# First full version of the fused DLRM tower kernel in raw Bass: gather, projection, compression, pairwise products and top MLP across five engines with hand-written semaphores

A Trainium2 kernel in raw Bass, reviewed for correctness before it was run.

## The reference

~~~python
import numpy as np
import jax
import jax.numpy as jnp
def _softmax(x, axis=-1):
    return jax.nn.softmax(x, axis=axis)
def _gelu(x):
    return jax.nn.gelu(x, approximate=True)
def _silu(x):
    return jax.nn.silu(x)
def _sigmoid(x):
    return jax.nn.sigmoid(x)
def _layernorm(x, axis=-1, eps=1e-05):
    m = jnp.mean(x, axis=axis, keepdims=True)
    v = jnp.var(x, axis=axis, keepdims=True)
    return (x - m) / jnp.sqrt(v + eps)
def _scatter_add(tgt, idx, src, axis=0):
    return tgt.at[idx].add(src)
def _segment_sum(src, seg, n):
    return jax.ops.segment_sum(src, seg, n)
kernel_name = 'mk_dlrm_tower_d1_rec_r8_52c200'
def setup_inputs(seed: int=0):
    np.random.seed(seed)
    _w = jnp.asarray
    def _rec_inputs():
        import jax
        import jax.numpy as jnp
        _tk = jax.random.key(seed)
        ids = jnp.stack([jax.random.randint(jax.random.fold_in(_tk, 200 + f), (2048,), 0, v, jnp.int32) for f, v in enumerate([125000, 1000, 1250, 125000, 125000, 1250, 12500, 12500, 1250, 12500, 1250, 12500, 12500, 1000, 12500, 1250, 1000, 12500, 1250, 1250, 1000, 12500, 1250, 1250, 1000, 1250])], axis=1)
        tbl_0 = 0.05 * jax.random.normal(jax.random.fold_in(_tk, 500 + 0), (125000, 64), jnp.float32)
        tbl_1 = 0.05 * jax.random.normal(jax.random.fold_in(_tk, 500 + 1), (1000, 64), jnp.float32)
        tbl_2 = 0.05 * jax.random.normal(jax.random.fold_in(_tk, 500 + 2), (1250, 64), jnp.float32)
        tbl_3 = 0.05 * jax.random.normal(jax.random.fold_in(_tk, 500 + 3), (125000, 64), jnp.float32)
        tbl_4 = 0.05 * jax.random.normal(jax.random.fold_in(_tk, 500 + 4), (125000, 64), jnp.float32)
        tbl_5 = 0.05 * jax.random.normal(jax.random.fold_in(_tk, 500 + 5), (1250, 64), jnp.float32)
        tbl_6 = 0.05 * jax.random.normal(jax.random.fold_in(_tk, 500 + 6), (12500, 64), jnp.float32)
        tbl_7 = 0.05 * jax.random.normal(jax.random.fold_in(_tk, 500 + 7), (12500, 64), jnp.float32)
        tbl_8 = 0.05 * jax.random.normal(jax.random.fold_in(_tk, 500 + 8), (1250, 64), jnp.float32)
        tbl_9 = 0.05 * jax.random.normal(jax.random.fold_in(_tk, 500 + 9), (12500, 64), jnp.float32)
        tbl_10 = 0.05 * jax.random.normal(jax.random.fold_in(_tk, 500 + 10), (1250, 64), jnp.float32)
        tbl_11 = 0.05 * jax.random.normal(jax.random.fold_in(_tk, 500 + 11), (12500, 64), jnp.float32)
        tbl_12 = 0.05 * jax.random.normal(jax.random.fold_in(_tk, 500 + 12), (12500, 64), jnp.float32)
        tbl_13 = 0.05 * jax.random.normal(jax.random.fold_in(_tk, 500 + 13), (1000, 64), jnp.float32)
        tbl_14 = 0.05 * jax.random.normal(jax.random.fold_in(_tk, 500 + 14), (12500, 64), jnp.float32)
        tbl_15 = 0.05 * jax.random.normal(jax.random.fold_in(_tk, 500 + 15), (1250, 64), jnp.float32)
        tbl_16 = 0.05 * jax.random.normal(jax.random.fold_in(_tk, 500 + 16), (1000, 64), jnp.float32)
        tbl_17 = 0.05 * jax.random.normal(jax.random.fold_in(_tk, 500 + 17), (12500, 64), jnp.float32)
        tbl_18 = 0.05 * jax.random.normal(jax.random.fold_in(_tk, 500 + 18), (1250, 64), jnp.float32)
        tbl_19 = 0.05 * jax.random.normal(jax.random.fold_in(_tk, 500 + 19), (1250, 64), jnp.float32)
        tbl_20 = 0.05 * jax.random.normal(jax.random.fold_in(_tk, 500 + 20), (1000, 64), jnp.float32)
        tbl_21 = 0.05 * jax.random.normal(jax.random.fold_in(_tk, 500 + 21), (12500, 64), jnp.float32)
        tbl_22 = 0.05 * jax.random.normal(jax.random.fold_in(_tk, 500 + 22), (1250, 64), jnp.float32)
        tbl_23 = 0.05 * jax.random.normal(jax.random.fold_in(_tk, 500 + 23), (1250, 64), jnp.float32)
        tbl_24 = 0.05 * jax.random.normal(jax.random.fold_in(_tk, 500 + 24), (1000, 64), jnp.float32)
        tbl_25 = 0.05 * jax.random.normal(jax.random.fold_in(_tk, 500 + 25), (1250, 64), jnp.float32)
        _rk = jax.random.fold_in(_tk, 7)
        r_dense_t = 7.22013e-05 + 1.00017 * jax.random.normal(jax.random.fold_in(_rk, 101), (2048, 256), jnp.float32)
        W_top1 = 0.0360844 * jax.random.normal(jax.random.fold_in(_tk, 801), (768, 512), jnp.float32)
        W_top2 = 0.0441942 * jax.random.normal(jax.random.fold_in(_tk, 802), (512, 256), jnp.float32)
        W_top3 = 0.0625 * jax.random.normal(jax.random.fold_in(_tk, 803), (256, 1), jnp.float32)
        b_top1 = jnp.zeros((512,), jnp.float32)
        b_top2 = jnp.zeros((256,), jnp.float32)
        return (r_dense_t, ids, tbl_0, tbl_1, tbl_2, tbl_3, tbl_4, tbl_5, tbl_6, tbl_7, tbl_8, tbl_9, tbl_10, tbl_11, tbl_12, tbl_13, tbl_14, tbl_15, tbl_16, tbl_17, tbl_18, tbl_19, tbl_20, tbl_21, tbl_22, tbl_23, tbl_24, tbl_25, W_top1, b_top1, W_top2, b_top2, W_top3)
    r_dense_t, ids, tbl_0, tbl_1, tbl_2, tbl_3, tbl_4, tbl_5, tbl_6, tbl_7, tbl_8, tbl_9, tbl_10, tbl_11, tbl_12, tbl_13, tbl_14, tbl_15, tbl_16, tbl_17, tbl_18, tbl_19, tbl_20, tbl_21, tbl_22, tbl_23, tbl_24, tbl_25, W_top1, b_top1, W_top2, b_top2, W_top3 = _rec_inputs()
    def _L0_rec_setup():
        import jax, jax.numpy as jnp
        import numpy as np
        EPS = 1e-05
        NI = 33
        TRIL_I, TRIL_J = np.tril_indices(NI, k=-1)
        def layer_norm(x, g, b):
            m = jnp.mean(x, axis=-1, keepdims=True)
            v = jnp.mean(jnp.square(x - m), axis=-1, keepdims=True)
            return (x - m) * jax.lax.rsqrt(v + EPS) * g + b
        key = jax.random.key(seed)
        ks = jax.random.split(key, 8)
        B, D_DENSE, N_SP, D_SP = (4096, 256, 26, 64)
        E, PROJ, MAXD, NFLAT = (128, 32, 512, 528)
        dense_t = jax.random.normal(ks[0], (B, D_DENSE), dtype=jnp.float32)
        sparse_t = jax.random.normal(ks[1], (B, N_SP, D_SP), dtype=jnp.float32)
        Wd = jax.random.normal(ks[2], (E, D_DENSE), dtype=jnp.float32) / np.sqrt(D_DENSE)
        Ws = jax.random.normal(ks[3], (E, D_SP), dtype=jnp.float32) / np.sqrt(D_SP)
        Wsi = jax.random.normal(ks[4], (PROJ, N_SP), dtype=jnp.float32) / np.sqrt(N_SP)
        Wl = jax.random.normal(ks[5], (MAXD, NFLAT), dtype=jnp.float32) / np.sqrt(NFLAT)
        gd = jnp.ones((E,), jnp.float32)
        bd = jnp.zeros((E,), jnp.float32)
        gs = jnp.ones((E,), jnp.float32)
        bs = jnp.zeros((E,), jnp.float32)
        gsi = jnp.ones((PROJ,), jnp.float32)
        bsi = jnp.zeros((PROJ,), jnp.float32)
        gl = jnp.ones((MAXD,), jnp.float32)
        bl = jnp.zeros((MAXD,), jnp.float32)
        return {'dense_t': dense_t, 'sparse_t': sparse_t, 'Wd': Wd, 'gd': gd, 'bd': bd, 'Ws': Ws, 'gs': gs, 'bs': bs, 'Wsi': Wsi, 'gsi': gsi, 'bsi': bsi, 'Wl': Wl, 'gl': gl, 'bl': bl, 'dims_in_use': 384}
    _L0_rec_all = _L0_rec_setup()
    _L0_rec_in = {k: v for k, v in _L0_rec_all.items() if k in ('Wd', 'gd', 'bd', 'Ws', 'gs', 'bs', 'Wsi', 'gsi', 'bsi', 'Wl', 'gl', 'bl')}
    del _L0_rec_all
    return {'r_dense_t': r_dense_t, 'ids': ids, 'tbl_0': tbl_0, 'tbl_1': tbl_1, 'tbl_2': tbl_2, 'tbl_3': tbl_3, 'tbl_4': tbl_4, 'tbl_5': tbl_5, 'tbl_6': tbl_6, 'tbl_7': tbl_7, 'tbl_8': tbl_8, 'tbl_9': tbl_9, 'tbl_10': tbl_10, 'tbl_11': tbl_11, 'tbl_12': tbl_12, 'tbl_13': tbl_13, 'tbl_14': tbl_14, 'tbl_15': tbl_15, 'tbl_16': tbl_16, 'tbl_17': tbl_17, 'tbl_18': tbl_18, 'tbl_19': tbl_19, 'tbl_20': tbl_20, 'tbl_21': tbl_21, 'tbl_22': tbl_22, 'tbl_23': tbl_23, 'tbl_24': tbl_24, 'tbl_25': tbl_25, 'W_top1': W_top1, 'b_top1': b_top1, 'W_top2': W_top2, 'b_top2': b_top2, 'W_top3': W_top3, 'L0_rec_Wd': _L0_rec_in['Wd'], 'L0_rec_gd': _L0_rec_in['gd'], 'L0_rec_bd': _L0_rec_in['bd'], 'L0_rec_Ws': _L0_rec_in['Ws'], 'L0_rec_gs': _L0_rec_in['gs'], 'L0_rec_bs': _L0_rec_in['bs'], 'L0_rec_Wsi': _L0_rec_in['Wsi'], 'L0_rec_gsi': _L0_rec_in['gsi'], 'L0_rec_bsi': _L0_rec_in['bsi'], 'L0_rec_Wl': _L0_rec_in['Wl'], 'L0_rec_gl': _L0_rec_in['gl'], 'L0_rec_bl': _L0_rec_in['bl']}
def reference(r_dense_t, ids, tbl_0, tbl_1, tbl_2, tbl_3, tbl_4, tbl_5, tbl_6, tbl_7, tbl_8, tbl_9, tbl_10, tbl_11, tbl_12, tbl_13, tbl_14, tbl_15, tbl_16, tbl_17, tbl_18, tbl_19, tbl_20, tbl_21, tbl_22, tbl_23, tbl_24, tbl_25, W_top1, b_top1, W_top2, b_top2, W_top3, L0_rec_Wd, L0_rec_gd, L0_rec_bd, L0_rec_Ws, L0_rec_gs, L0_rec_bs, L0_rec_Wsi, L0_rec_gsi, L0_rec_bsi, L0_rec_Wl, L0_rec_gl, L0_rec_bl):
    import jax
    import jax.numpy as jnp
    def _L0_rec_ref(dense_t, sparse_t, Wd, gd, bd, Ws, gs, bs, Wsi, gsi, bsi, Wl, gl, bl, dims_in_use):
        import jax, jax.numpy as jnp
        import numpy as np
        EPS = 1e-05
        NI = 33
        TRIL_I, TRIL_J = np.tril_indices(NI, k=-1)
        def layer_norm(x, g, b):
            m = jnp.mean(x, axis=-1, keepdims=True)
            v = jnp.mean(jnp.square(x - m), axis=-1, keepdims=True)
            return (x - m) * jax.lax.rsqrt(v + EPS) * g + b
        x = layer_norm(dense_t @ Wd.T, gd, bd)
        y = layer_norm(jnp.einsum('bnd,ed->bne', sparse_t, Ws), gs, bs)
        y = jnp.einsum('bne,pn->bep', y, Wsi)
        y = layer_norm(y, gsi, bsi)
        y = jnp.swapaxes(y, 1, 2)
        T = jnp.concatenate([x[:, None, :], y], axis=1)
        Z = jnp.einsum('bnd,bmd->bnm', T, T)
        Zflat = Z[:, TRIL_I, TRIL_J]
        out = layer_norm(Zflat @ Wl.T, gl, bl)
        maxd = out.shape[-1]
        mask = (jnp.arange(maxd) < dims_in_use).astype(out.dtype)
        return out * mask
    e = jnp.stack([tbl_0[ids[:, 0]], tbl_1[ids[:, 1]], tbl_2[ids[:, 2]], tbl_3[ids[:, 3]], tbl_4[ids[:, 4]], tbl_5[ids[:, 5]], tbl_6[ids[:, 6]], tbl_7[ids[:, 7]], tbl_8[ids[:, 8]], tbl_9[ids[:, 9]], tbl_10[ids[:, 10]], tbl_11[ids[:, 11]], tbl_12[ids[:, 12]], tbl_13[ids[:, 13]], tbl_14[ids[:, 14]], tbl_15[ids[:, 15]], tbl_16[ids[:, 16]], tbl_17[ids[:, 17]], tbl_18[ids[:, 18]], tbl_19[ids[:, 19]], tbl_20[ids[:, 20]], tbl_21[ids[:, 21]], tbl_22[ids[:, 22]], tbl_23[ids[:, 23]], tbl_24[ids[:, 24]], tbl_25[ids[:, 25]]], axis=1)
    z = _L0_rec_ref(r_dense_t, e, L0_rec_Wd, L0_rec_gd, L0_rec_bd, L0_rec_Ws, L0_rec_gs, L0_rec_bs, L0_rec_Wsi, L0_rec_gsi, L0_rec_bsi, L0_rec_Wl, L0_rec_gl, L0_rec_bl, 384)
    z = z.reshape(z.shape[0], -1)
    h = jnp.concatenate([z, r_dense_t], axis=1)
    h = jnp.maximum(h @ W_top1 + b_top1, 0.0)
    h = jnp.maximum(h @ W_top2 + b_top2, 0.0)
    y = h @ W_top3
    return y
_drawn_inputs = setup_inputs
def setup_inputs(seed=0):
    import zlib
    import numpy as np
    out = dict(_drawn_inputs(seed))
    spreads = {'b_top1': (0.0, 0.1),
     'b_top2': (0.0, 0.1),
     'L0_rec_gd': (1.0, 0.6),
     'L0_rec_bd': (0.0, 0.8),
     'L0_rec_gs': (1.0, 0.6),
     'L0_rec_bs': (0.0, 0.1),
     'L0_rec_gsi': (1.0, 0.2),
     'L0_rec_bsi': (0.0, 0.1),
     'L0_rec_gl': (1.0, 0.2),
     'L0_rec_bl': (0.0, 0.1)}
    factors = {}
    for name, (base, spread) in spreads.items():
        noise = np.random.default_rng([zlib.crc32(name.encode()), seed]).standard_normal(out[name].shape)
        drawn = base * np.exp(spread * noise) if base else spread * noise
        out[name] = jnp.asarray(drawn.astype(out[name].dtype))
    for name, factor in factors.items():
        out[name] = (out[name] * factor).astype(out[name].dtype)
    return out
~~~

## The kernel

A first version; none has passed the check yet.

The kernel runs the whole recommendation tower on one core. It gathers 26 embeddings per sample, projects and normalises them, compresses them to 32 items, forms pairwise dot products, and feeds the normalised result with the dense features into the top MLP. Layer-norm means are removed by centring the weights once, so only variances are computed at run time. Work on tile t+2 (transpose and project) is interleaved with compress and pair work on tile t through one `ORDER` list shared by the tensor, scalar and vector engines. Credit semaphores let the buffer-reuse waits hold from the first trip.

~~~python
from contextlib import ExitStack
import concourse.bass as bass
from concourse import mybir
P = 128
ALU = mybir.AluOpType
ACT = mybir.ActivationFunctionType
F32 = mybir.dt.float32
AX_X = mybir.AxisListType.X
EPS = 1e-5
CREDIT = {
    "transposed": 8, "emb_t_ready": 1, "projected": 7, "scaled": 2, "compressed": 16, "var_ready": 2,
    "z_read": 2, "paired": 4, "regrouped_act": 2, "regrouped_dve": 2, "top_read": 1,
}
def dlrm_tower(nc: bass.Bass, ids, tables, dense_t, ident, wd_t, ws_t2, wsi_t4, block_mask, first_block, bs_row,
               gs_rows, gsi_rows, bsi_rows, columns, wl_pairs, w_top1, w_top2, out):
    B, N = ids.shape
    D = tables[0].shape[1]
    E = wd_t.shape[1]
    FD = dense_t.shape[0]
    PR = wsi_t4.shape[1]
    JJ, O = wl_pairs.shape[1:]
    H1, H2 = w_top1.shape[1], w_top2.shape[1]
    FC = FD // P
    Q = P // PR
    QN = Q * N
    G = P // Q
    TILES = B // P
    JT = 4
    SUPER = TILES // JT
    SB = JT * P
    UN = 8
    GU = G // UN
    UR = Q * GU
    NPAIR = N // 2
    TP = 4
    TCH = -(-NPAIR // TP)
    PP = 2
    PCH = -(-NPAIR // PP)
    OC = O // P
    ZC = 3
    H1C, H2C = H1 // P, H2 // P
    TOPS = OC + 1 + H1C + H2C + 1
    assert (B, N, D, E, PR, O) == (2048, 26, 64, 128, 32, 512) and JJ * Q == PR
    scratch = [nc.dram_tensor(f"normed_dram{s}", (P * N, E), F32, kind="Internal").ap() for s in range(2)]
    with ExitStack() as ctx:
        def sb(name, shape, dt=F32):
            return ctx.enter_context(nc.sbuf_tensor(name, shape, dt))
        def psum(name, shape):
            return ctx.enter_context(nc.psum_tensor(name, shape, F32))
        def sem(name):
            return ctx.enter_context(nc.semaphore(name))
        ident_sb = sb("ident_sb", [P, P])
        ones = sb("ones", [P, P])
        eps = sb("eps", [P, 1])
        wd = sb("wd", [P, FC, E])
        ws2 = sb("ws2", [P, E])
        ws_block = sb("ws_block", [P, 2 * E])
        wsi4 = sb("wsi4", [QN, PR])
        wsi_c = sb("wsi_c", [QN, Q, PR])
        mask = sb("mask", [QN, Q])
        first = sb("first", [QN, 1])
        wsi_block = sb("wsi_block", [QN + 1, P])
        sum_row = sb("sum_row", [1, P])
        gs_b = sb("gs_b", [P, E])
        gsi_b = sb("gsi_b", [P, PR])
        bsi_b = sb("bsi_b", [P, PR])
        cols = sb("cols", [P, columns.shape[1]])
        wl = sb("wl", [P, JJ, O])
        w1 = sb("w1", [P, ZC + FC, H1])
        w2 = sb("w2", [P, H1C, H2])
        dense = sb("dense", [P, FC, B])
        x_all = sb("x_all", [P, B])
        means = sb("means", [P, FC + 2 + JJ])
        at = 0
        col = {}
        for name, k in (("gd", 1), ("bd", 1), ("gl", OC), ("bl", OC), ("b1", H1C), ("b2", H2C), ("w3", H2C)):
            col[name] = [cols[:, at + c:at + c + 1] for c in range(k)]
            at += k
        idx = [sb(f"idx{s}", [P, N], ids.dtype) for s in range(2)]
        emb = [sb(f"emb{s}", [P, N * D]) for s in range(2)]
        emb_t = [sb(f"emb_t{s}", [P, TP * P]) for s in range(2)]
        junk = sb("junk", [P, E])
        proj_ss = [sb(f"proj_ss{s}", [P, 2 * PP]) for s in range(2)]
        proj_sd = [sb(f"proj_sd{s}", [P, 2 * PP]) for s in range(2)]
        proj_rs = [sb(f"proj_rs{s}", [P, 2 * PP]) for s in range(2)]
        normed = [sb(f"normed{s}", [P, N, E]) for s in range(2)]
        by_group = [sb(f"by_group{s}", [QN + 1, G, E]) for s in range(2)]
        z_sq = [sb(f"z_sq{s}", [P, UR, PR]) for s in range(2)]
        z_var = [sb(f"z_var{s}", [P, UR]) for s in range(2)]
        z_sd = [sb(f"z_sd{s}", [P, UR]) for s in range(2)]
        z_rs = [sb(f"z_rs{s}", [P, UR]) for s in range(2)]
        z_n = [sb(f"z_n{s}", [P, UR, PR]) for s in range(2)]
        z_g = [sb(f"z_g{s}", [P, UR, PR]) for s in range(2)]
        items = [sb(f"items{s}", [P, UR, PR + 1]) for s in range(4)]
        pairs = sb("pairs", [P, JJ, SB])
        pair_c = sb("pair_c", [P, OC, SB])
        pair_sq = sb("pair_sq", [P, OC, SB])
        wide_sd = sb("wide_sd", [P, SB])
        wide_rs = sb("wide_rs", [P, SB])
        hidden0 = sb("hidden0", [P, ZC, SB])
        hidden1 = pair_sq
        hidden2 = pair_c
        y_row = sb("y_row", [1, B])
        emb_t_ps = psum("emb_t_ps", [P, TP * P])
        proj_ps = [psum(f"proj_ps{s}", [P, 2 * PP * E]) for s in range(2)]
        z_ps = [psum(f"z_ps{s}", [P, UR, PR]) for s in range(2)]
        gram_ps = [psum(f"gram_ps{s}", [P, G // 2, PR]) for s in range(2)]
        top_ps = psum("top_ps", [P, SB])
        top_bank = [top_ps[:, :]] + [g[:, :, :].rearrange("p a b -> p (a b)") for g in gram_ps]
        weights_in = sem("weights_in")
        late_in = sem("late_in")
        bias_row_in = sem("bias_row_in")
        consts_set = sem("consts_set")
        prep_done = sem("prep_done")
        prep_read = sem("prep_read")
        centred = sem("centred")
        x_scaled = sem("x_scaled")
        ids_in = [sem(f"ids_in{s}") for s in range(2)]
        gathered = [sem(f"gathered{s}") for s in range(2)]
        stored = [sem(f"stored{s}") for s in range(2)]
        loaded = [sem(f"loaded{s}") for s in range(2)]
        transposed = sem("transposed")
        emb_t_ready = sem("emb_t_ready")
        projected = sem("projected")
        proj_sq = sem("proj_sq")
        proj_std = sem("proj_std")
        proj_rstd = sem("proj_rstd")
        scaled = sem("scaled")
        compressed = sem("compressed")
        squared = sem("squared")
        var_ready = sem("var_ready")
        z_std = sem("z_std")
        z_rstd = sem("z_rstd")
        z_read = sem("z_read")
        z_scaled = sem("z_scaled")
        items_ready = sem("items_ready")
        paired = sem("paired")
        regrouped_act = sem("regrouped_act")
        regrouped_dve = sem("regrouped_dve")
        top_done = sem("top_done")
        top_read = sem("top_read")
        hidden0_step = sem("hidden0_step")
        pool_turn = sem("pool_turn")
        y_out = sem("y_out")
        C = CREDIT
        block = ctx.enter_context(nc.Block())
        @block.sync
        def _(sp):
            ids_v = ids.rearrange("(t p) n -> t p n", p=P)
            def load_ids(t, s):
                sp.dma_start(idx[s][:, :], ids_v[bass.ds(t, 1), :, :].rearrange("a p n -> (a p) n")).then_inc(ids_in[s], 16)
            load_ids(0, 0)
            load_ids(1, 1)
            for s in range(2):
                sp.sem_inc(stored[s], 16)
            sp.dma_start(ws2[:, :], ws_t2).then_inc(weights_in, 16)
            sp.dma_start(ident_sb[:, :], ident).then_inc(weights_in, 16)
            sp.dma_start(wd[:, :, :], wd_t.rearrange("(c p) e -> p c e", p=P)).then_inc(weights_in, 16)
            sp.dma_start(wsi4[:, :], wsi_t4).then_inc(weights_in, 16)
            sp.dma_start(mask[:, :], block_mask).then_inc(weights_in, 16)
            sp.dma_start(first[:, :], first_block).then_inc(weights_in, 16)
            sp.dma_start(gs_b[:, :], gs_rows).then_inc(weights_in, 16)
            sp.dma_start(gsi_b[:, :], gsi_rows).then_inc(weights_in, 16)
            sp.dma_start(bsi_b[:, :], bsi_rows).then_inc(weights_in, 16)
            sp.dma_start(cols[:, :], columns).then_inc(weights_in, 16)
            sp.dma_start(dense[:, :, :], dense_t.rearrange("(c p) b -> p c b", p=P)).then_inc(weights_in, 16)
            for s in range(2):
                sp.dma_start(by_group[s][QN:QN + 1, :, :], bs_row.rearrange("(a g) e -> a g e", a=1)).then_inc(bias_row_in, 16)
            sp.dma_start(wl[:, :, :], wl_pairs).then_inc(late_in, 16)
            sp.dma_start(w1[:, 0:ZC, :], w_top1[0:ZC * P, :].rearrange("(c p) h -> p c h", p=P)).then_inc(late_in, 16)
            sp.dma_start(w1[:, ZC:ZC + FC, :], w_top1[O:O + FD, :].rearrange("(c p) h -> p c h", p=P)).then_inc(late_in, 16)
            sp.dma_start(w2[:, :, :], w_top2.rearrange("(c p) h -> p c h", p=P)).then_inc(late_in, 16)
            sp.wait_ge(prep_read, 1)
            sp.dma_start(wsi_block[QN:QN + 1, :], sum_row[0:1, :]).then_inc(bias_row_in, 16)
            def tile(i, j, more):
                t, s, k = JT * i + j, j % 2, 2 * i + j // 2
                if more:
                    sp.wait_ge(gathered[s], 16 * N * (k + 1))
                    load_ids(t + 2, s)
                sp.wait_ge(scaled, C["scaled"] + PCH * (t + 1))
                sp.dma_start(scratch[s].rearrange("(p n) e -> p (n e)", n=N),
                             normed[s][:, :, :].rearrange("p n e -> p (n e)")).then_inc(stored[s], 16)
                sp.wait_ge(stored[s], 16 * (k + 2))
                sp.wait_ge(compressed, C["compressed"] + UN * (t - 1))
                sp.dma_start(by_group[s][0:QN, :, :],
                             scratch[s].rearrange("(g r) e -> r g e", r=QN)).then_inc(loaded[s], 16)
            with sp.Fori(0, SUPER - 1) as i:
                for j in range(JT):
                    tile(i, j, True)
            for j in range(JT):
                tile(SUPER - 1, j, j < 2)
        @block.gpsimd
        def _(pool):
            with pool.Fori(0, SUPER) as i:
                for j in range(JT):
                    t, s, k = JT * i + j, j % 2, 2 * i + j // 2
                    pool.wait_ge(ids_in[s], 16 * (k + 1))
                    pool.wait_ge(transposed, C["transposed"] + TCH * (t - 1))
                    pool.sem_inc(pool_turn, 1)
                    for n in range(N):
                        pool.indirect_dma_start(
                            emb[s][:, D * n:D * (n + 1)], None, tables[n][:, :],
                            bass.IndirectOffsetOnAxis(ap=idx[s][:, n:n + 1], axis=0)).then_inc(gathered[s], 16)
        ORDER = [("z", 0), ("t", 0), ("z", 1), ("p", 0), ("p", 1), ("t", 1), ("g", 0), ("z", 2), ("p", 2),
                 ("g", 1), ("z", 3), ("p", 3), ("t", 2), ("g", 2), ("z", 4), ("p", 4), ("g", 3), ("z", 5),
                 ("t", 3), ("g", 4), ("z", 6), ("g", 5), ("z", 7), ("p", 5), ("g", 6), ("p", 6), ("g", 7)]
        AHEAD = [x for x in ORDER if x[0] in "tp"]
        def pairs_in(chunk, size):
            return min(size, NPAIR - chunk * size)
        def regroup_block(j, h, q, jg):
            dst = pairs[PR * jg:PR * (jg + 1), :, P * j + P // 2 * h + q:P * j + P // 2 * (h + 1):Q]
            src = gram_ps[h][PR * q:PR * (q + 1), :, JJ * jg:JJ * (jg + 1)].rearrange("p g j -> p j g")
            return dst, src
        @block.tensor
        def _(pe):
            for name, s in (("transposed", transposed), ("projected", projected), ("compressed", compressed),
                            ("paired", paired)):
                pe.sem_inc(s, C[name])
            def transpose(t, j, c):
                if c == 0:
                    pe.wait_ge(gathered[j % 2], 8 * N * (t - j % 2) + 16 * N)
                pe.wait_ge(emb_t_ready, C["emb_t_ready"] + TCH * t + c)
                for a in range(pairs_in(c, TP)):
                    at = 2 * D * (TP * c + a)
                    last = pe.transpose(emb_t_ps[:, P * a:P * (a + 1)], emb[j % 2][:, at:at + 2 * D], ident_sb[:, :])
                last.then_inc(transposed, 1)
            def project(t, j, c):
                if c % 2 == 0:
                    pe.wait_ge(emb_t_ready, C["emb_t_ready"] + TCH * t + c // 2 + 1)
                pe.wait_ge(scaled, PCH * t + c + 1)
                for a in range(pairs_in(c, PP)):
                    at = P * (PP * (c % 2) + a)
                    last = pe.matmul(proj_ps[(j + c) % 2][:, 2 * E * a:2 * E * (a + 1)], emb_t[c // 2 % 2][:, at:at + P],
                                     ws_block[:, :], start=True, stop=True)
                last.then_inc(projected, 1)
            def compress(t, j, k, m):
                if m == 0:
                    pe.wait_ge(loaded[j % 2], 16 * (k + 1))
                pe.wait_ge(z_read, UN * t + m + 1)
                for a in range(GU):
                    last = pe.matmul(z_ps[m % 2][:, Q * a:Q * (a + 1), :], by_group[j % 2][:, GU * m + a, :],
                                     wsi_block[:, :], start=True, stop=True)
                last.then_inc(compressed, 1)
            def pair(t, m):
                h = m // (UN // 2)
                if m % (UN // 2) == 0:
                    pe.wait_ge(regrouped_act, 2 * t + h + 1)
                    pe.wait_ge(regrouped_dve, 2 * t + h + 1)
                pe.wait_ge(items_ready, UN * t + m + 1)
                it = items[m % 4]
                for a in range(GU):
                    g = GU * (m % (UN // 2)) + a
                    for q in range(Q):
                        r = Q * a + q
                        last = pe.matmul(gram_ps[h][PR * q:PR * (q + 1), g, :], it[:, r, 1:PR + 1], it[:, r, 0:PR],
                                         start=True, stop=True)
                last.then_inc(paired, 1)
            def ahead(t, j):
                for kind, c in AHEAD:
                    transpose(t, j, c) if kind == "t" else project(t, j, c)
            pe.wait_ge(consts_set, 4)
            pe.matmul(top_ps[0:1, 0:P], first[:, :], wsi_c[:, :, :].rearrange("r q p -> r (q p)"),
                      start=True, stop=True).then_inc(prep_done, 1)
            ahead(0, 0)
            ahead(1, 1)
            for blk in range(SUPER):
                pe.wait_ge(prep_read, 2 * blk + 1)
                for c in range(FC):
                    last = pe.matmul(top_ps[:, :], wd[:, c, :], dense[:, c, SB * blk:SB * (blk + 1)],
                                     start=c == 0, stop=c == FC - 1)
                last.then_inc(prep_done, 1)
                pe.wait_ge(prep_read, 2 * blk + 2)
                pe.matmul(top_ps[:, :], ones[:, :], pair_sq[:, 0, :], start=True, stop=True).then_inc(prep_done, 1)
            pe.wait_ge(bias_row_in, 48)
            pe.wait_ge(prep_read, 2 * SUPER + 1)
            def tile(i, j, more):
                t, k = JT * i + j, 2 * i + j // 2
                for kind, c in ORDER:
                    if kind == "z":
                        compress(t, j, k, c)
                    elif kind == "g":
                        pair(t, c)
                    elif more and kind == "t":
                        transpose(t + 2, j, c)
                    elif more and kind == "p":
                        project(t + 2, j, c)
            def top(i):
                def begin(k):
                    if k >= 3:
                        pe.wait_ge(top_read, C["top_read"] + TOPS * i + k - 2)
                    return top_bank[k % 3]
                for oc in range(OC):
                    if oc == 0:
                        pe.wait_ge(regrouped_act, C["regrouped_act"] + 2 * JT * (i + 1))
                        pe.wait_ge(regrouped_dve, C["regrouped_dve"] + 2 * JT * (i + 1))
                    dst = begin(oc)
                    for jj in range(JJ):
                        last = pe.matmul(dst, wl[:, jj, P * oc:P * (oc + 1)], pairs[:, jj, :],
                                         start=jj == 0, stop=jj == JJ - 1)
                    last.then_inc(top_done, 1)
                dst = begin(OC)
                pe.wait_ge(top_read, C["top_read"] + TOPS * i + OC)
                for oc in range(OC):
                    last = pe.matmul(dst, ones[:, :], pair_sq[:, oc, :], start=oc == 0, stop=oc == OC - 1)
                last.then_inc(top_done, 1)
                for h in range(H1C):
                    dst = begin(OC + 1 + h)
                    for c in range(FC):
                        pe.matmul(dst, w1[:, ZC + c, P * h:P * (h + 1)], dense[:, c, bass.ds(SB * i, SB)],
                                  start=c == 0, stop=False)
                    for c in range(ZC):
                        if h == 0 and c == 0:
                            pe.wait_ge(hidden0_step, 3 * (i + 1))
                        last = pe.matmul(dst, w1[:, c, P * h:P * (h + 1)], hidden0[:, c, :], start=False, stop=c == ZC - 1)
                    last.then_inc(top_done, 1)
                for h in range(H2C):
                    dst = begin(OC + 1 + H1C + h)
                    pe.wait_ge(top_read, C["top_read"] + TOPS * i + OC + 1 + H1C)
                    for c in range(H1C):
                        last = pe.matmul(dst, w2[:, c, P * h:P * (h + 1)], hidden1[:, c, :],
                                         start=c == 0, stop=c == H1C - 1)
                    last.then_inc(top_done, 1)
                dst = begin(TOPS - 1)
                pe.wait_ge(top_read, C["top_read"] + TOPS * i + TOPS - 1)
                for c in range(H2C):
                    last = pe.matmul(dst[0:1, :], col["w3"][c], hidden2[:, c, :], start=c == 0, stop=c == H2C - 1)
                last.then_inc(top_done, 1)
                pe.wait_ge(top_read, C["top_read"] + TOPS * (i + 1))
            pe.wait_ge(late_in, 64)
            pe.wait_ge(consts_set, 6)
            with pe.Fori(0, SUPER - 1) as i:
                for j in range(JT):
                    tile(i, j, True)
                top(i)
            for j in range(JT):
                tile(SUPER - 1, j, j < 2)
            top(SUPER - 1)
        @block.scalar
        def _(act):
            for name, s in (("emb_t_ready", emb_t_ready), ("regrouped_act", regrouped_act), ("top_read", top_read)):
                act.sem_inc(s, C[name])
            def copy_emb_t(t, c):
                act.wait_ge(transposed, C["transposed"] + TCH * t + c + 1)
                before = PCH * t + (2 * c - 2 if c >= 2 else c - 1)
                act.wait_ge(projected, C["projected"] + before)
                w = P * pairs_in(c, TP)
                act.activation(emb_t[c % 2][:, 0:w], emb_t_ps[:, 0:w], ACT.Copy).then_inc(emb_t_ready, 1)
            def square_proj(t, j, c):
                act.wait_ge(projected, C["projected"] + PCH * t + c + 1)
                s = (j + c) % 2
                for a in range(2 * pairs_in(c, PP)):
                    last = act.activation(junk[:, :], proj_ps[s][:, E * a:E * (a + 1)], ACT.Square,
                                          accum_out=proj_ss[s][:, a:a + 1])
                last.then_inc(proj_sq, 1)
            def std_proj(t, j, c):
                s, w = (j + c) % 2, 2 * pairs_in(c, PP)
                act.wait_ge(proj_sq, PCH * t + c + 1)
                act.activation(proj_sd[s][:, 0:w], proj_ss[s][:, 0:w], ACT.Sqrt, bias=eps[:, :],
                               scale=1.0 / E).then_inc(proj_std, 1)
            def square_z(t, m):
                act.wait_ge(compressed, C["compressed"] + UN * t + m + 1)
                act.wait_ge(var_ready, UN * t + m + 1)
                act.activation(z_sq[m % 2][:, :, :], z_ps[m % 2][:, :, :], ACT.Square).then_inc(squared, 1)
            def std_z(t, m):
                act.wait_ge(var_ready, C["var_ready"] + UN * t + m + 1)
                act.activation(z_sd[m % 2][:, :], z_var[m % 2][:, :], ACT.Sqrt, bias=eps[:, :],
                               scale=1.0 / PR).then_inc(z_std, 1)
            def regroup(t, j, h):
                act.wait_ge(paired, C["paired"] + UN * t + UN // 2 * (h + 1))
                last = None
                for q in range(Q):
                    for jg in range(0, 2):
                        last = act.activation(*regroup_block(j, h, q, jg), ACT.Copy)
                last.then_inc(regrouped_act, 1)
            def ahead(t, j):
                waiting = None
                for kind, c in AHEAD:
                    if kind == "t":
                        copy_emb_t(t, c)
                    else:
                        square_proj(t, j, c)
                        std_proj(t, j, c)
            act.wait_ge(consts_set, 3)
            act.wait_ge(prep_done, 1)
            act.activation(sum_row[:, :], top_ps[0:1, 0:P], ACT.Copy).then_inc(prep_read, 1)
            ahead(0, 0)
            ahead(1, 1)
            for blk in range(SUPER):
                act.wait_ge(prep_done, 2 * blk + 2)
                if blk >= 1:
                    act.wait_ge(x_scaled, 4 * blk)
                act.activation(pair_c[:, 0, :], top_ps[:, :], ACT.Copy)
                act.activation(pair_sq[:, 0, :], top_ps[:, :], ACT.Square).then_inc(prep_read, 1)
                act.wait_ge(prep_done, 2 * blk + 3)
                act.activation(wide_sd[:, :], top_ps[:, :], ACT.Sqrt, bias=eps[:, :], scale=1.0 / E).then_inc(prep_read, 1)
            def tile(i, j, more):
                t = JT * i + j
                for kind, c in ORDER:
                    if kind == "z":
                        square_z(t, c)
                        std_z(t, c)
                    elif kind == "g":
                        if c % (UN // 2) == UN // 2 - 1:
                            regroup(t, j, c // (UN // 2))
                    elif more and kind == "t":
                        copy_emb_t(t + 2, c)
                    elif more and kind == "p":
                        square_proj(t + 2, j, c)
                        std_proj(t + 2, j, c)
            def top(i):
                def ready(k):
                    act.wait_ge(top_done, TOPS * i + k + 1)
                    return top_bank[k % 3]
                for oc in range(OC):
                    src = ready(oc)
                    act.activation(pair_c[:, oc, :], src, ACT.Copy)
                    act.activation(pair_sq[:, oc, :], src, ACT.Square).then_inc(top_read, 1)
                act.activation(wide_sd[:, :], ready(OC), ACT.Sqrt, bias=eps[:, :], scale=1.0 / O).then_inc(top_read, 1)
                for h in range(H1C):
                    act.activation(hidden1[:, h, :], ready(OC + 1 + h), ACT.Relu, bias=col["b1"][h]).then_inc(top_read, 1)
                for h in range(H2C):
                    act.activation(hidden2[:, h, :], ready(OC + 1 + H1C + h), ACT.Relu,
                                   bias=col["b2"][h]).then_inc(top_read, 1)
                act.activation(y_row[0:1, bass.ds(SB * i, SB)], ready(TOPS - 1)[0:1, :], ACT.Copy).then_inc(top_read, 1)
            with act.Fori(0, SUPER - 1) as i:
                for j in range(JT):
                    tile(i, j, True)
                top(i)
            for j in range(JT):
                tile(SUPER - 1, j, j < 2)
            top(SUPER - 1)
            act.wait_ge(top_read, C["top_read"] + TOPS * SUPER)
            act.dma_start(out.rearrange("b a -> a b"), y_row[:, :]).then_inc(y_out, 16)
            act.wait_ge(y_out, 16)
        @block.vector
        def _(dve):
            for name, s in (("scaled", scaled), ("var_ready", var_ready), ("z_read", z_read),
                            ("regrouped_dve", regrouped_dve)):
                dve.sem_inc(s, C[name])
            dve.memset(ones[:, :], 1.0)
            dve.memset(eps[:, :], EPS)
            dve.memset(ws_block[:, :], 0.0).then_inc(consts_set, 1)
            dve.wait_ge(weights_in, 16 * 11)
            def centre(dst, src, mean, width, step):
                dve.tensor_reduce(mean, src, AX_X, ALU.add).then_inc(centred, 1)
                dve.wait_ge(centred, step)
                dve.tensor_scalar(mean, mean, 1.0 / width, None, ALU.mult).then_inc(centred, 1)
                dve.wait_ge(centred, step + 1)
                return dve.tensor_tensor(dst, src, mean.to_broadcast(list(src.shape)) if mean.ndim == src.ndim
                                         else mean.unsqueeze(mean.ndim).to_broadcast(list(src.shape)), ALU.subtract)
            dve.wait_ge(consts_set, 1)
            centre(ws2[:, :], ws2[:, :], means[:, 0:1], E, 1).then_inc(centred, 1)
            dve.wait_ge(centred, 3)
            for s in range(2):
                last = dve.tensor_copy(ws_block[D * s:D * (s + 1), E * s:E * (s + 1)], ws2[D * s:D * (s + 1), :])
            last.then_inc(consts_set, 1)
            centre(wd[:, :, :], wd[:, :, :], means[:, 2:2 + FC], E, 4).then_inc(consts_set, 1)
            centre(wsi4[:, :], wsi4[:, :], means[0:QN, 1:2], PR, 6).then_inc(centred, 1)
            dve.wait_ge(centred, 8)
            for q in range(Q):
                dve.tensor_copy(wsi_c[:, q, :], wsi4[:, :])
                last = dve.tensor_scalar(wsi_block[0:QN, PR * q:PR * (q + 1)], wsi4[:, :], mask[:, q:q + 1], None, ALU.mult)
            last.then_inc(consts_set, 1)
            def recip_proj(t, j, c):
                s, w = (j + c) % 2, 2 * pairs_in(c, PP)
                dve.wait_ge(proj_std, PCH * t + c + 1)
                dve.reciprocal(proj_rs[s][:, 0:w], proj_sd[s][:, 0:w]).then_inc(proj_rstd, 1)
            def scale_proj(t, j, k, c):
                s = (j + c) % 2
                if c == 0:
                    dve.wait_ge(stored[j % 2], 16 * (k + 1))
                dve.wait_ge(proj_rstd, PCH * t + c + 1)
                for a in range(2 * pairs_in(c, PP)):
                    last = dve.scalar_tensor_tensor(
                        out=normed[j % 2][:, 2 * PP * c + a, :], in0=proj_ps[s][:, E * a:E * (a + 1)],
                        scalar=proj_rs[s][:, a:a + 1], in1=gs_b[:, :], op0=ALU.mult, op1=ALU.mult)
                last.then_inc(scaled, 1)
            def reduce_z(t, m):
                dve.wait_ge(squared, UN * t + m + 1)
                dve.tensor_reduce(z_var[m % 2][:, :], z_sq[m % 2][:, :, :], AX_X, ALU.add).then_inc(var_ready, 1)
            def finish_items(t, m):
                s = m % 2
                dve.wait_ge(z_std, UN * t + m + 1)
                dve.reciprocal(z_rs[s][:, :], z_sd[s][:, :]).then_inc(z_rstd, 1)
                dve.wait_ge(paired, UN * t + m + 1)
                dve.tensor_copy(items[m % 4][:, :, 0], x_all[:, bass.ds(P * t + UR * m, UR)])
                dve.wait_ge(z_rstd, UN * t + m + 1)
                dve.tensor_tensor(z_n[s][:, :, :], z_ps[s][:, :, :],
                                  z_rs[s][:, :].unsqueeze(2).to_broadcast([P, UR, PR]), ALU.mult).then_inc(z_read, 1)
                dve.wait_ge(z_read, C["z_read"] + UN * t + m + 1)
                dve.tensor_tensor(z_g[s][:, :, :], z_n[s][:, :, :],
                                  gsi_b[:, :].unsqueeze(1).to_broadcast([P, UR, PR]), ALU.mult).then_inc(z_scaled, 1)
                dve.wait_ge(z_scaled, UN * t + m + 1)
                dve.tensor_tensor(items[m % 4][:, :, 1:PR + 1], z_g[s][:, :, :],
                                  bsi_b[:, :].unsqueeze(1).to_broadcast([P, UR, PR]), ALU.add).then_inc(items_ready, 1)
            def regroup(t, j, h):
                dve.wait_ge(paired, C["paired"] + UN * t + UN // 2 * (h + 1))
                for q in range(Q):
                    for jg in range(2, 4):
                        last = dve.tensor_copy(*regroup_block(j, h, q, jg))
                last.then_inc(regrouped_dve, 1)
            def ahead(t, j):
                for kind, c in AHEAD:
                    if kind == "p":
                        recip_proj(t, j, c)
                        scale_proj(t, j, 0, c)
            ahead(0, 0)
            ahead(1, 1)
            for blk in range(SUPER):
                xs = x_all[:, SB * blk:SB * (blk + 1)]
                dve.wait_ge(prep_read, 2 * blk + 3)
                dve.reciprocal(wide_rs[:, :], wide_sd[:, :]).then_inc(x_scaled, 1)
                dve.wait_ge(x_scaled, 4 * blk + 1)
                dve.tensor_tensor(xs, pair_c[:, 0, :], wide_rs[:, :], ALU.mult).then_inc(x_scaled, 1)
                dve.wait_ge(x_scaled, 4 * blk + 2)
                dve.tensor_scalar(xs, xs, col["gd"][0], col["bd"][0], ALU.mult, ALU.add).then_inc(x_scaled, 2)
            dve.wait_ge(late_in, 64)
            centre(wl[:, :, :], wl[:, :, :], means[:, 2 + FC:2 + FC + JJ], O, 9).then_inc(consts_set, 2)
            dve.wait_ge(x_scaled, 4 * SUPER)
            def tile(i, j, more):
                t, k = JT * i + j, 2 * i + j // 2
                for kind, c in ORDER:
                    if kind == "z":
                        reduce_z(t, c)
                        if c >= 1:
                            finish_items(t, c - 1)
                        if c == UN - 1:
                            finish_items(t, c)
                    elif kind == "g":
                        if c % (UN // 2) == UN // 2 - 1:
                            regroup(t, j, c // (UN // 2))
                    elif more and kind == "p":
                        recip_proj(t + 2, j, c)
                        scale_proj(t + 2, j, k + 1, c)
            def top(i):
                step = 3 * i
                dve.wait_ge(top_read, C["top_read"] + TOPS * i + OC + 1)
                dve.reciprocal(wide_rs[:, :], wide_sd[:, :]).then_inc(hidden0_step, 1)
                dve.wait_ge(hidden0_step, step + 1)
                dve.tensor_tensor(hidden0[:, :, :], pair_c[:, 0:ZC, :],
                                  wide_rs[:, :].unsqueeze(1).to_broadcast([P, ZC, SB]), ALU.mult).then_inc(hidden0_step, 1)
                dve.wait_ge(hidden0_step, step + 2)
                for c in range(ZC):
                    last = dve.tensor_scalar(hidden0[:, c, :], hidden0[:, c, :], col["gl"][c], col["bl"][c],
                                             ALU.mult, ALU.add)
                last.then_inc(hidden0_step, 1)
            with dve.Fori(0, SUPER - 1) as i:
                for j in range(JT):
                    tile(i, j, True)
                top(i)
            for j in range(JT):
                tile(SUPER - 1, j, j < 2)
            top(SUPER - 1)
def kernel(**inputs):
    import numpy as np
    import concourse.bacc as bacc
    from concourse.bass_utils import run_bass_kernel_spmd
    a = {k: np.ascontiguousarray(v) for k, v in inputs.items()}
    N, D = 26, 64
    E = a["L0_rec_Wd"].shape[0]
    PR = a["L0_rec_Wsi"].shape[0]
    O = a["L0_rec_Wl"].shape[0]
    Q, JJ = 128 // PR, PR // (128 // PR)
    def columns(v):
        return v.reshape(-1, 128).T
    wl = np.zeros((Q, PR, JJ, O), np.float32)
    wl_t = a["L0_rec_Wl"].T
    for p in range(PR):
        for j in range(p + 1):
            wl[j // JJ, p, j % JJ] = wl_t[p * (p + 1) // 2 + j]
    arrays = {"ids": a["ids"]}
    for n in range(N):
        arrays[f"tbl_{n}"] = a[f"tbl_{n}"]
    arrays.update(
        dense_t=a["r_dense_t"].T,
        ident=np.eye(128, dtype=np.float32),
        wd_t=a["L0_rec_Wd"].T,
        ws_t2=np.concatenate([a["L0_rec_Ws"].T] * 2, axis=0),
        wsi_t4=np.concatenate([a["L0_rec_Wsi"].T] * Q, axis=0),
        block_mask=np.repeat(np.eye(Q, dtype=np.float32), N, axis=0),
        first_block=np.repeat(np.eye(Q, dtype=np.float32)[:, 0:1], N, axis=0),
        bs_row=np.tile(a["L0_rec_bs"], (128 // Q, 1)),
        gs_rows=np.tile(a["L0_rec_gs"], (128, 1)),
        gsi_rows=np.tile(a["L0_rec_gsi"], (128, 1)),
        bsi_rows=np.tile(a["L0_rec_bsi"], (128, 1)),
        columns=np.concatenate([columns(a[k]) for k in ("L0_rec_gd", "L0_rec_bd", "L0_rec_gl", "L0_rec_bl",
                                                        "b_top1", "b_top2")] + [columns(a["W_top3"][:, 0])], axis=1),
        wl_pairs=wl.reshape(128, JJ, O),
        w_top1=a["W_top1"],
        w_top2=a["W_top2"],
    )
    arrays = {f"in_{k}": np.ascontiguousarray(v) for k, v in arrays.items()}
    nc = bacc.Bacc("TRN2", target_bir_lowering=False, num_devices=1)
    aps = [nc.dram_tensor(k, v.shape, mybir.dt.from_np(v.dtype), kind="ExternalInput").ap() for k, v in arrays.items()]
    out = nc.dram_tensor("out_y", (a["ids"].shape[0], 1), mybir.dt.float32, kind="ExternalOutput").ap()
    dlrm_tower(nc, aps[0], aps[1:1 + N], *aps[1 + N:], out)
    r = run_bass_kernel_spmd(nc, [arrays], core_ids=[0])
    return r.results[0]["out_y"]
~~~

## The check

The check is the build for the chip, then a run in the instruction-level simulator with its race detector on. The run must end, and the outputs must be finite and agree with the reference within bounds. The ways it can end:

A. it passes
B. a data race: two accesses to the same memory (SBUF, PSUM or DRAM) that nothing orders, a PSUM bank conflict among them
C. a semaphore race: a wait that different increments can meet, or an increment or clear that is not ordered with a wait and can change what the wait sees
D. deadlock or hang: instructions wait on each other for ever, whether the build finds the cycle, the simulator stops, or the run times out
E. NaN or inf turns up in an output or on the way
F. wrong values: finite, but they differ from the reference by more than the check allows
G. a read of memory that was never written or still holds another tile's data, or an access out of bounds
H. the build refuses the kernel: no space, an operand or instruction that the hardware rules do not allow, or a check of the builder such as low-precision accumulation
I. the chip stops the program with an error

## The review, before the run

**Space.** Summing the `sb(...)` calls gives about 211.4 kB per partition, against about 208 KiB usable, so it fits narrowly. PSUM is `emb_t_ps` 1, `proj_ps` 2, `z_ps` 2, `gram_ps` 2 and `top_ps` 1, which is exactly eight banks.

**Setup counts.**
- `weights_in` has 11 DMAs and a wait of `16 * 11`. `late_in` has 4 and 64. `bias_row_in` has 3 and 48.
- `consts_set` goes 1, 2, 3, 4, then 6. The `centred` steps 1, 4, 6 and 9 match the increments.
- Vector read-after-write pairs in `centre`, `finish_items` and `top` each have a wait.

**Gather and ids.** `emb[s]` is refilled after `C["transposed"] + TCH * (t - 1)`, which is all four transposes of tile t-2. `idx[s]` is reloaded after `16 * N * (k + 1)`, the full gather count. Both are safe.

**Project path.**
- `proj_ps[(j + c) % 2]` is the parity of 7t+c. The wait `PCH * t + c + 1` with credit 2 means chunk x-2 has been scaled.
- The `emb_t` reuse thresholds in `copy_emb_t` are 7t-1, 7t, 7t+2 and 7t+4, which match the last readers.

**DRAM scratch.** The load waits for `16 * (k + 2)` on `stored`. The next store into the same scratch follows `scaled` of tile t. The vector engine reaches that only after `reduce_z(t-2, 0)`, which follows `loaded` of t-2. It is ordered transitively.

**Compress and items.** `z_read` credit 2, `var_ready` credit 2 and `paired` credit 4 match two `z_ps`, two `z_sq` and four `items` buffers. The sample index 16m+4a+q agrees between `by_group`, `items` and `x_all`.

**Deadlock.** Walking `ORDER`, every `g` m needs `finish_items(m)`, which needs `reduce_z(m+1)`. `z` m+1 always precedes `g` m on the tensor engine, and unit 7 is finished inside `z` 7. `top` drains `top_read` before its banks return to pairing. No cycle was found.

**Layout and numerics.**
- `wl[j // JJ, p, j % JJ]` with flat index p(p+1)/2+j matches the strict lower triangle.
- The mask of 384 matches `ZC = 3`. The dense rows start at `O`. Variances carry `eps`.
- All of `pairs` is written before `top` reads it. Unused pairs meet zero weights.
- `hidden1` and `hidden2` alias `pair_sq` and `pair_c` only after their last readers, gated by `top_done`.

**Least trusted place: the two `regroup` functions.** Both engines wait on the same value, `C["paired"] + UN * t + UN // 2 * (h + 1)`, and nothing orders one against the other.
- The scalar engine runs `for jg in range(0, 2)` and the vector engine `for jg in range(2, 4)`. Each loops over q from 0 to 3.
- The source in `regroup_block` is `gram_ps[h][PR * q:PR * (q + 1), :, JJ * jg:JJ * (jg + 1)]`. For q = 0 both engines read partitions 0–31 of the same bank, at disjoint columns.
- The split is by `jg`, so it separates the destination partitions in `pairs` but not the source bank or quadrant.
- `regrouped_act` and `regrouped_dve` protect the bank only from the next tensor write.

The Trainium skill's page "PSUM — Partial Sum Buffer" says any two engines on one bank and 32-partition quadrant collide. That includes a scalar read against a vector read, at disjoint columns too, and the colliding reads return wrong data. There are 32 such pairs of regroups (16 tiles, two halves). Everywhere else the two engines read a bank in sequence (`square_proj` then `scale_proj`, `square_z` then `finish_items`) or use different banks. Splitting by q would not by itself order all accesses but would keep the quadrants apart.

The remaining doubt is whether the detector counts two unordered reads as a bank conflict. If it requires a write, no other unordered pair was found.

**Builder risk.** `compress` passes a three-dimensional output with a two-dimensional moving operand, many waits take register expressions, and SBUF headroom is about 1.5 kB.

Chances: A 0.33, B 0.47, C 0.03, D 0.04, E 0.01, F 0.03, G 0.02, H 0.06, I 0.01.

Forecast: B

## The result

The version failed with a data race.

~~~text
RaceCondition: Single-core race (core 0)
WRITE(junk) without proper synchronization with prior op WRITE(junk) which is Activation instruction #3, but this WRITE is only synchronized with Activation instructions through #2.
Prior Instruction I-2864 : ACT Activation wait:S[projected]>=8 out=[dt.float32@junk_set:[[128, 128], [1, 128]], dt.float32@proj_ss0_set:[[4, 128], [1, 1]]] in=[dt.float32@proj_ps0_set:[[512, 128], [1, 128]], 0, 1, 0] func=ActivationFunctionType.Square 
Current Instruction I-2865 : ACT Activation out=[dt.float32@junk_set:[[128, 128], [1, 128]], dt.float32@proj_ss0_set+1:[[4, 128], [1, 1]]] in=[dt.float32@proj_ps0_set+128:[[512, 128], [1, 128]], 0, 1, 0] func=ActivationFunctionType.Square 
~~~

## The repair

A later version passed the same check. Against the failing version:

~~~diff
--- before.py
+++ after.py
@@ -9,7 +9,7 @@
 EPS = 1e-5
 CREDIT = {
     "transposed": 8, "emb_t_ready": 1, "projected": 7, "scaled": 2, "compressed": 16, "var_ready": 2,
-    "z_read": 2, "paired": 4, "regrouped_act": 2, "regrouped_dve": 2, "top_read": 1,
+    "z_read": 2, "paired": 4, "regrouped_act": 1, "regrouped_dve": 1, "top_read": 1,
 }
 def dlrm_tower(nc: bass.Bass, ids, tables, dense_t, ident, wd_t, ws_t2, wsi_t4, block_mask, first_block, bs_row,
                gs_rows, gsi_rows, bsi_rows, columns, wl_pairs, w_top1, w_top2, out):
@@ -79,7 +79,7 @@
         idx = [sb(f"idx{s}", [P, N], ids.dtype) for s in range(2)]
         emb = [sb(f"emb{s}", [P, N * D]) for s in range(2)]
         emb_t = [sb(f"emb_t{s}", [P, TP * P]) for s in range(2)]
-        junk = sb("junk", [P, E])
+        junk = [sb(f"junk{s}", [P, 2 * PP, E]) for s in range(2)]
         proj_ss = [sb(f"proj_ss{s}", [P, 2 * PP]) for s in range(2)]
         proj_sd = [sb(f"proj_sd{s}", [P, 2 * PP]) for s in range(2)]
         proj_rs = [sb(f"proj_rs{s}", [P, 2 * PP]) for s in range(2)]
@@ -90,7 +90,6 @@
         z_sd = [sb(f"z_sd{s}", [P, UR]) for s in range(2)]
         z_rs = [sb(f"z_rs{s}", [P, UR]) for s in range(2)]
         z_n = [sb(f"z_n{s}", [P, UR, PR]) for s in range(2)]
-        z_g = [sb(f"z_g{s}", [P, UR, PR]) for s in range(2)]
         items = [sb(f"items{s}", [P, UR, PR + 1]) for s in range(4)]
         pairs = sb("pairs", [P, JJ, SB])
         pair_c = sb("pair_c", [P, OC, SB])
@@ -244,8 +243,7 @@
             def pair(t, m):
                 h = m // (UN // 2)
                 if m % (UN // 2) == 0:
-                    pe.wait_ge(regrouped_act, 2 * t + h + 1)
-                    pe.wait_ge(regrouped_dve, 2 * t + h + 1)
+                    pe.wait_ge(regrouped_dve if h else regrouped_act, t + 1)
                 pe.wait_ge(items_ready, UN * t + m + 1)
                 it = items[m % 4]
                 for a in range(GU):
@@ -291,8 +289,8 @@
                     return top_bank[k % 3]
                 for oc in range(OC):
                     if oc == 0:
-                        pe.wait_ge(regrouped_act, C["regrouped_act"] + 2 * JT * (i + 1))
-                        pe.wait_ge(regrouped_dve, C["regrouped_dve"] + 2 * JT * (i + 1))
+                        pe.wait_ge(regrouped_act, C["regrouped_act"] + JT * (i + 1))
+                        pe.wait_ge(regrouped_dve, C["regrouped_dve"] + JT * (i + 1))
                     dst = begin(oc)
                     for jj in range(JJ):
                         last = pe.matmul(dst, wl[:, jj, P * oc:P * (oc + 1)], pairs[:, jj, :],
@@ -349,7 +347,7 @@
                 act.wait_ge(projected, C["projected"] + PCH * t + c + 1)
                 s = (j + c) % 2
                 for a in range(2 * pairs_in(c, PP)):
-                    last = act.activation(junk[:, :], proj_ps[s][:, E * a:E * (a + 1)], ACT.Square,
+                    last = act.activation(junk[s][:, a, :], proj_ps[s][:, E * a:E * (a + 1)], ACT.Square,
                                           accum_out=proj_ss[s][:, a:a + 1])
                 last.then_inc(proj_sq, 1)
             def std_proj(t, j, c):
@@ -367,9 +365,8 @@
                                scale=1.0 / PR).then_inc(z_std, 1)
             def regroup(t, j, h):
                 act.wait_ge(paired, C["paired"] + UN * t + UN // 2 * (h + 1))
-                last = None
                 for q in range(Q):
-                    for jg in range(0, 2):
+                    for jg in range(Q):
                         last = act.activation(*regroup_block(j, h, q, jg), ACT.Copy)
                 last.then_inc(regrouped_act, 1)
             def ahead(t, j):
@@ -400,8 +397,8 @@
                         square_z(t, c)
                         std_z(t, c)
                     elif kind == "g":
-                        if c % (UN // 2) == UN // 2 - 1:
-                            regroup(t, j, c // (UN // 2))
+                        if c == UN // 2 - 1:
+                            regroup(t, j, 0)
                     elif more and kind == "t":
                         copy_emb_t(t + 2, c)
                     elif more and kind == "p":
@@ -488,15 +485,15 @@
                 dve.tensor_tensor(z_n[s][:, :, :], z_ps[s][:, :, :],
                                   z_rs[s][:, :].unsqueeze(2).to_broadcast([P, UR, PR]), ALU.mult).then_inc(z_read, 1)
                 dve.wait_ge(z_read, C["z_read"] + UN * t + m + 1)
-                dve.tensor_tensor(z_g[s][:, :, :], z_n[s][:, :, :],
+                dve.tensor_tensor(z_n[s][:, :, :], z_n[s][:, :, :],
                                   gsi_b[:, :].unsqueeze(1).to_broadcast([P, UR, PR]), ALU.mult).then_inc(z_scaled, 1)
                 dve.wait_ge(z_scaled, UN * t + m + 1)
-                dve.tensor_tensor(items[m % 4][:, :, 1:PR + 1], z_g[s][:, :, :],
+                dve.tensor_tensor(items[m % 4][:, :, 1:PR + 1], z_n[s][:, :, :],
                                   bsi_b[:, :].unsqueeze(1).to_broadcast([P, UR, PR]), ALU.add).then_inc(items_ready, 1)
             def regroup(t, j, h):
                 dve.wait_ge(paired, C["paired"] + UN * t + UN // 2 * (h + 1))
                 for q in range(Q):
-                    for jg in range(2, 4):
+                    for jg in range(Q):
                         last = dve.tensor_copy(*regroup_block(j, h, q, jg))
                 last.then_inc(regrouped_dve, 1)
             def ahead(t, j):
@@ -527,8 +524,8 @@
                         if c == UN - 1:
                             finish_items(t, c)
                     elif kind == "g":
-                        if c % (UN // 2) == UN // 2 - 1:
-                            regroup(t, j, c // (UN // 2))
+                        if c == UN - 1:
+                            regroup(t, j, 1)
                     elif more and kind == "p":
                         recip_proj(t + 2, j, c)
                         scale_proj(t + 2, j, k + 1, c)
~~~

## Which parts matter

Each of these was run through the same check:

- the repair without its part at lines 12 to 12 (from `"z_read": 2, "paired": 4, "regrouped_act": 2, "regrouped_dve": 2, "top`) of the failing version: passed the check
- only the part of the repair at lines 352 to 372 (from `last = act.activation(junk[:, :], proj_ps[s][:, E * a:E * (a + 1)], AC`) of the failing version: was refused by the build ("IndexError: too many indices for AP: access pattern is 1-dimensional, but 3 were indexed /   line 338, in dlrm_tower: @block.scalar /   line 385, in _: ahead(0, 0)")
- the repair without its part at lines 82 to 93 (from `junk = sb("junk", [P, E])`) of the failing version: was refused by the build ("IndexError: too many indices for AP: access pattern is 1-dimensional, but 3 were indexed /   line 337, in dlrm_tower: @block.scalar /   line 384, in _: ahead(0, 0)")
- the repair without its part at lines 247 to 295 (from `pe.wait_ge(regrouped_act, 2 * t + h + 1)`) of the failing version: deadlocked ("DeadlockException: Deadlock detected! / simulate(): machine quiescent with 7 timeline(s) still parked — deadlock: /   core 0 I-153: parked on SemWait { wait: SyncWait { sync_type: semaphore, id: 122, ant_name: Some("scaled"), wait_mode: sem_ge_reg, wait_value: None, wait_reg: Some("SP_tmp_150") }, receive_overhead_ns: 0 }")
- the repair without its part at lines 499 to 531 (from `for jg in range(2, 4):`) of the failing version: failed with a data race ("PsumBankConflict: PSUM bank conflict (core 0): Activation READ(gram_ps0) and the earlier DVE READ(gram_ps0) both use PSUM bank 5, partitions 0-31, and nothing orders them: the earlier instruction is DVE instruction #155 and engine Activation is only synchronized with DVE instructions through #148. Two engines may not access one 2048-byte PSUM bank within the same 32-partition quadrant at the same time, reads included and whether or not their bytes overlap (here partitions 0-31 on DVE and 0-31 on Activation): the bank is one single-ported RAM per partitio")
- only the part of the repair at lines 12 to 12 (from `"z_read": 2, "paired": 4, "regrouped_act": 2, "regrouped_dve": 2, "top`) of the failing version: failed with a data race, as before

## Why

**The fault.** `square_proj` issues up to four activations in a row. Each one names the same full-width output: `last = act.activation(junk[:, :], proj_ps[s][:, E * a:E * (a + 1)], ACT.Square,`. The wanted result is `accum_out=proj_ss[s][:, a:a + 1]`, which has its own column for each `a`. `junk` is one `[P, E]` buffer, nothing waits between the four writes, and only the last increments `proj_sq`. The detector does not take issue order on the scalar engine as ordering two writes to the same bytes.

**The message, counted out.** The scalar engine's first activations are the `sum_row` copy, `copy_emb_t(0, 0)`, then `square_proj(0, 0, 0)` with `a` = 0 and 1. The first square waits for `C["projected"] + PCH * t + c + 1` = 7 + 0 + 0 + 1 = 8, which is the printed `wait:S[projected]>=8`. That wait covers `copy_emb_t(0, 0)`, because `project` waited on `emb_t_ready` before its matmul. If activations are numbered from one, this is "only synchronized with Activation instructions through #2". The square with `a` = 0 is then #3, and the next square writes `junk` unsynchronised with it. The outputs `proj_ss0_set` and `proj_ss0_set+1` do not overlap, so only `junk` collides.

Between chunks the order already held, since `std_proj` makes the scalar engine wait on `proj_sq`. Inside a tile there are six chunks of four squares and one of two, so 19 unordered neighbouring pairs.

**What removes it.** `junk` becomes two `[P, 2 * PP, E]` buffers written as `junk[s][:, a, :]`, so no two squares of a chunk share bytes. This removes the overlap itself rather than hiding it. The declaration and the index belong together: both runs that had the new index without the new declaration were refused with the IndexError.

Dropping `z_g` and reusing `z_n` is not part of the cure. By the shapes, `junk` grows by 3,584 bytes per partition and `z_g` frees 4,096. The declared buffers summed to 211,392 bytes against about 208 KiB, so the freed space appears to be what lets the larger `junk` fit (not run alone).

**A second fault behind the first.** In the failing version both engines' `regroup` read the same `gram_ps[h]` bank and quadrants, with nothing ordering them. The repair gives half 0 to the scalar engine and half 1 to the vector engine. Without the vector part (lines 499 to 531) the run failed with `PsumBankConflict` between two reads of `gram_ps0`, so the check counts reads against reads.

The changed waits at lines 247 to 295 go with that split. Without them, `pair(0, 4)` on the tensor engine waits for `regrouped_dve` >= 2 while the credit is 1. The vector engine's next increment comes after its wait for `paired` >= 4 + 8, and that needs `pair(0, 7)`, which stands later in the tensor engine's program than `pair(0, 4)`. This agrees with the deadlock seen; the printed line shows only the sync engine parked on `scaled`.

The credit change at line 12 is not needed: the repair passed without it, and line 12 alone failed as before. By the code, `items_ready` orders the reuse anyway, since `finish_items` of a tile follows the previous tile's regroups.

**Not settled.** No run changed only `junk`, so the order in which the failing version would have met its second fault was not run. A single `[P, 2 * PP, E]` `junk` would probably be enough, given the `proj_sq` wait (not run).

## On a chip

The reported fault should do no harm on a chip: by the code nothing ever reads `junk`, and the sums land in separate `proj_ss` columns, so here essentially only the checker objects. The second fault can do harm when the two reads overlap in time: the Trainium skill's "PSUM — Partial Sum Buffer" says a ScalarE read and a VectorE read of one bank and quadrant at the same time raise a collision error and mostly return wrong data.

## The review in hindsight

The letter was right but the place was not. The review chose B for the two `regroup` functions. That conflict is real, as the run without lines 499 to 531 shows, but the check stopped earlier, on `junk`.

The gap shows at "Vector read-after-write pairs in `centre`, `finish_items` and `top` each have a wait." That sentence holds, but it covers one engine and one kind of hazard. Write-after-write on the scalar engine was never examined, yet the review concluded "no other unordered pair was found". The loop `for a in range(2 * pairs_in(c, PP)):` around `act.activation(junk[:, :], ...` shows a fixed output inside a loop with no wait.

The doubt left open, whether two reads count as a conflict, is closed by the `PsumBankConflict` run: "reads included". The skill page the review cited says the same of the chip, but it does not speak of the detector.

## What to carry to other kernels

In raw Bass code, list every output of every instruction, including throwaway outputs beside an `accum_out`, and check that no loop, matmuls of one row tile on the tensor engine aside, writes the same bytes twice without a wait or an explicit drain, even on one engine. Give each such write its own columns, or put a wait or an explicit drain between them. When two engines share the draining of PSUM, split the work by bank or by source quadrant, because two unordered reads of one bank and quadrant are a conflict even at disjoint columns. When such a split changes how often a semaphore is incremented, recount every wait on it in the same change.
